# A change to a kernel

A Trainium2 kernel in raw Bass. Each change is traced through the code before it is run; then its result is given, and at the end why.

## The inputs

From the reference program:

~~~python
kernel_name = 'mk_gnn_ffn_d1_gnn_r8_44c12b'
~~~

The reference program's inputs, by name, type and shape:

~~~text
x: float32 [6250, 256]
src: int32 [106250]
dst: int32 [106250]
edge_type_400: int32 [106250]
L0_gnn_rel1: float32 [400, 256]
L0_gnn_W_in1: float32 [256, 256]
L0_gnn_W_out1: float32 [256, 256]
L0_gnn_W_loop1: float32 [256, 256]
L0_gnn_b1: float32 [256]
L0_gnn_rel2: float32 [400, 256]
L0_gnn_W_in2: float32 [256, 256]
L0_gnn_W_out2: float32 [256, 256]
L0_gnn_W_loop2: float32 [256, 256]
L0_gnn_b2: float32 [256]
L0_gnn_res: float32 [1]
L0_gnn_mu_w: float32 [256, 256]
L0_gnn_mu_b: float32 [256]
L0_ffn_Wr: float32 [256, 8]
L0_ffn_br: float32 [8]
L0_ffn_W1: float32 [8, 256, 512]
L0_ffn_b1: float32 [8, 512]
L0_ffn_W2: float32 [8, 512, 256]
L0_ffn_b2: float32 [8, 256]
L0_ffn_gamma: float32 [256]
L0_ffn_beta: float32 [256]
~~~

## The kernel

This version passes the check below. Parts that the changes do not touch are left out, as marked.

~~~python
from contextlib import ExitStack
import concourse.bass as bass
from concourse import mybir
ALU = mybir.AluOpType
# ... lines 5 to 11 stand in the diff
ds = bass.ds
P = 128
NODES, DIM = 6250, 256
DC = DIM // P
CHUNK = 2 * P
CHUNKS = -(-NODES // CHUNK)
NODES_PAD = CHUNKS * CHUNK
EDGES = 106250
HALF = EDGES // 2
GROUP = 4
RING = 16
GROUPS_IN_RING = RING // GROUP
TILES_HALF = -(-HALF // (P * RING)) * RING
TILES = 2 * TILES_HALF
GROUPS = TILES // GROUP
STEPS = TILES // RING
WIN = 64
HOT_ACT = 2
WINDOWS = -(-NODES // WIN)
ACC_W = NODES_PAD
# ... lines 32 to 40 stand in the diff
assert 0 < REST and 2 * REST <= P
HID = 512
HC = HID // P
EXPERTS = 8
# ... lines 45 to 49 left out
def wait_past(eng, sem, value):
    if not isinstance(value, int) or value > 0:
        eng.wait_ge(sem, value)
def wait_apart(eng, sem, value, passed):
    if not isinstance(value, int) or value > 0:
        eng.wait_ge(sem, value)
        eng.sem_inc(passed, 1)
# ... lines 57 to 74 left out
class Scope:
# ... lines 76 to 82 left out
    def sb(self, name, shape, dt=F32):
        return self.ctx.enter_context(self.nc.sbuf_tensor(f"{self.name}_{name}", shape, dt))
    def ps(self, name, shape, dt=F32):
        return self.ctx.enter_context(self.nc.psum_tensor(f"{self.name}_{name}", shape, dt))
    def sem(self, name):
        self.sems.append(self.nc.alloc_semaphore(f"{self.name}_{name}"))
        return self.sems[-1]
def rows_of(dram, c):
    return dram[ds(c * CHUNK, CHUNK), :].rearrange("(j p) d -> p j d", p=P)
def product(pe, out, a, b, first=True, last=True):
# ... lines 93 to 105 stand in the diff
        gmin = group_max[:, 0]
        gmax = group_max[:, 1]
        half_at = s.sb("half_at", [P, GROUPS])
        acc_at = s.sb("acc_at", [P, GROUPS])
        span = s.sb("span", [P, GROUPS])
# ... lines 111 to 115 left out
        mv = s.sb("mv", [P, BUFS, 2, 2])
        rstd = s.sb("rstd", [P, BUFS, 2])
# ... lines 118 to 125 stand in the diff
        zeroed = s.sem("zeroed")
        chain = s.sem("chain")
# ... lines 128 to 136 left out
        passed = s.sem("passed")
        block = ctx.enter_context(nc.Block())
# ... lines 139 to 145 stand in the diff
                wait_past(sp, emb_done, c + 1 - BUFS)
                sp.dma_start(x_rows[:, b], rows_of(x, c)).then_inc(x_in[b], 16)
            def store(c, b, n):
                sp.wait_ge(emb_done, c + 1)
                sp.dma_start(rows_of(emb, c), e_rows[:, b]).then_inc(stored[b], 16)
                sp.wait_ge(copied, c + 1)
                sp.dma_start(emb_t[ds(c, 1)].rearrange("o p f -> p (o f)"),
                             e_t[:, b].rearrange("p k n -> p (k n)")).then_inc(stored[b], 16)
# ... lines 154 to 160 stand in the diff
        def _(pool):
            pool.memset(K["ident"][:], 0.0).then_inc(consts, 1)
            pool.memset(K["ones_r"][:].bitcast(F32), 1.0).then_inc(consts, 1)
            pool.iota(K["type_of"][:], [[P, RCHUNKS]], base=0, channel_multiplier=1,
                      allow_small_or_imprecise_dtypes=True).then_inc(consts, 1)
            pool.memset(K["minus_half"][:], -0.5).then_inc(consts, 1)
            pool.memset(K["eps"][:], EPS).then_inc(consts, 1)
            pool.memset(K["zeros"][:], 0.0).then_inc(consts, 1)
            pool.iota(K["node_iota"][:], [[1, WIN]], base=0, channel_multiplier=0,
                      allow_small_or_imprecise_dtypes=True).then_inc(consts, 1)
            pool.iota(half_at[:], [[ACC_W, 2], [0, GROUPS // 2]], base=0, channel_multiplier=0,
                      allow_small_or_imprecise_dtypes=True).then_inc(consts, 1)
# ... lines 173 to 179 stand in the diff
            def inverse_deviation(c, b, n):
                pool.wait_ge(mv_done, 2 * c + 2)
                wait_past(pool, emb_done, c + 1 - BUFS)
                pool.tensor_tensor(rstd[:, b], mv[:, b, :, 1], K["eps"][:], ALU.add).then_inc(rstd_done, 1)
                pool.wait_ge(rstd_done, 2 * c + 1)
                pool.tensor_tensor(rstd[:, b], rstd[:, b], K["minus_half"][:, 0:2], ALU.pow).then_inc(rstd_done, 1)
            over_chunks(pool, (0, inverse_deviation), ring=BUFS)
        @block.vector
        def _(dve):
# ... lines 189 to 200 stand in the diff
            def moments(c, b, n):
                dve.wait_ge(x_in[b], 16 * (n + 1))
# ... lines 203 to 205 left out
                for j in range(2):
                    wait_apart(dve, stats_done, 2 * c + 1 + j, passed)
                    dve.bn_aggr(mv[:, b, j], stats[:, b, j]).then_inc(mv_done, 1)
            def normalize(c, b, n):
# ... lines 210 to 212 left out
                for j in range(2):
                    ins = dve.tensor_scalar(e_rows[:, b, j], x_rows[:, b, j], mv[:, b, j, 0:1],
                                            rstd[:, b, j:j + 1], ALU.subtract, ALU.mult)
                ins.then_inc(emb_done, 1)
            over_chunks(dve, (0, moments), (1, normalize), ring=BUFS)
            dve.wait_ge(reduced, 1)
            dve.wait_ge(consts, 9)
            dve.tensor_tensor(span[:], gmax, gmin, ALU.add).then_inc(chain, 1)
# ... lines 221 to 227 stand in the diff
            dve.tensor_copy(K["acc_at"][:], acc_at[:]).then_inc(chain, 1)
            dve.tensor_reduce(span_max[:], span[:], AX_X, ALU.max).then_inc(chain, 1)
            dve.wait_ge(chain, 12)
            dve.tensor_copy(K["span"][:], span_max[:]).then_inc(chain, 1)
            dve.tensor_scalar(K["type_of"][32:64, FULL:], K["type_of"][32:64, FULL:], -32.0, None,
# ... lines 233 to 238 stand in the diff
            def transpose(c, b, n):
                pe.wait_ge(emb_done, c + 1)
                wait_past(pe, copied, c + 1 - BUFS)
                for k in range(DC):
                    for j in range(2):
                        ins = pe.transpose(tr[b][:, k, j * P:(j + 1) * P],
                                           e_rows[:, b, j, k * P:(k + 1) * P], K["ident"][:])
                ins.then_inc(tr_done, 1)
            over_chunks(pe, (0, transpose), ring=BUFS)
        @block.scalar
        def _(act):
            def copy(c, b, n):
                act.wait_ge(tr_done, c + 1)
                wait_past(act, stored[b], 32 * n)
                act.copy(e_t[:, b], tr[b][:]).then_inc(copied, 1)
            def clear(c, b, n):
# ... lines 255 to 263 stand in the diff
    def turn(i, q):
        for lag, stage in stages:
            step = i + (q - lag) // GROUPS_IN_RING
            g = GROUPS_IN_RING * i + q - lag
            if not isinstance(g, int) or 0 <= g < GROUPS:
                stage(g, (q - lag) % GROUPS_IN_RING, step)
    apart = 2 if rolled else STEPS
    for i in range(apart):
        for q in range(GROUPS_IN_RING):
            turn(i, q)
    if rolled:
        with eng.Fori(apart, STEPS) as i:
            for q in range(GROUPS_IN_RING):
# ... lines 277 to 289 stand in the diff
        m_hi = s.sb("m_hi", [P, 2, GROUP, DIM + 2], F32R)
        m_lo = s.sb("m_lo", [P, 2, GROUP, DIM], F32R)
        sel = s.sb("sel", [P, GROUPS_IN_RING, (GROUP + 1) * WIN], F32R)
        sums_sb = s.sb("sums_sb", [WIN, 2, DIM + 2])
# ... lines 294 to 305 stand in the diff
        hot_act = s.sem("hot_act")
        rel_done = s.sem("rel_done")
        selected = s.sem("selected")
        messages = s.sem("messages")
        hi_done = s.sem("hi_done")
        lo_done = s.sem("lo_done")
        filled = s.sem("filled")
        summed = s.sem("summed")
        sums_copied = s.sem("sums_copied")
        turned = s.sem("turned")
        acc_added = s.sem("acc_added")
        deg_added = s.sem("deg_added")
        win_step = s.sem("win_step")
        win_selected = s.sem("win_selected")
        win_summed = s.sem("win_summed")
        win_added = s.sem("win_added")
# ... lines 322 to 344 stand in the diff
                                            bass.IndirectOffsetOnAxis(ap=at, axis=0)).then_inc(gathered[q], 16)
            over_groups(pool, (0, gather))
        @block.scalar
        def _(act):
            act.dma_start(rel_sb[:, 0:FULL, :], rel[0:FULL * P, :].rearrange("(c p) d -> p c d", p=P))\
               .then_inc(rel_in, 16)
            act.wait_ge(rel_zero, 1)
            for at in (0, 32):
                act.dma_start(rel_sb[at:at + REST, FULL, :], rel[FULL * P:RELS, :]).then_inc(rel_in, 16)
# ... lines 354 to 365 stand in the diff
                    ins = act.activation(hot[:, q % 2, c], hot[:, q % 2, c].bitcast(F32), ACT.Relu,
                                         bias=1.0, scale=-1.0)
                ins.then_inc(hot_act, 1)
            def copy_sums(g, q, i):
                act.wait_ge(summed, g + 1)
                wait_past(act, turned, g - 1)
# ... lines 372 to 380 stand in the diff
            dve.memset(sel[:].bitcast(F32), 0.0).then_inc(filled, 1)
            dve.memset(m_hi[:, :, :, DIM:].bitcast(F32), 0.0).then_inc(filled, 1)
            dve.wait_ge(filled, 2)
            dve.memset(m_hi[:, :, :, DIM:DIM + 1].bitcast(F32), 1.0).then_inc(filled, 1)
# ... lines 385 to 387 left out
            dve.tensor_tensor(rel_lo[:], rel_sb[:, 0:FULL, :], rel_hi[:, 0:FULL, :].bitcast(F32),
                              ALU.subtract).then_inc(rel_split, 1)
# ... lines 390 to 411 stand in the diff
                                         dst.unsqueeze(2).to_broadcast([P, GROUP, WIN]), ALU.is_equal)
            def add(b, base, acc_at, added, counted):
                part = K["acc"][:, ds(acc_at, WIN), :]
                dve.tensor_tensor(part, part, sums_t[b][:, 0:DC, :].rearrange("p k n -> p n k"),
                                  ALU.add).then_inc(added, 1)
                if first:
                    part = K["deg"][:, ds(base, WIN)]
                    dve.tensor_tensor(part, part, sums_t[b][:, DC, :], ALU.add).then_inc(counted, 1)
            def short():
                def one_window(g, q, i):
                    wait_past(dve, summed, g + 1 - GROUPS_IN_RING)
# ... lines 423 to 440 stand in the diff
                    with dve.Fori(0, WINDOWS) as w:
                        dve.wait_ge(win_step, g * (2 * WINDOWS + 1) + 2 * w + 1)
                        dve.tensor_scalar(win_base[:], win_base[:], float(WIN), None, ALU.add).then_inc(win_step, 1)
                        dve.wait_ge(win_step, g * (2 * WINDOWS + 1) + 2 * w + 2)
                        dve.tensor_scalar(shifted[:], K["dst"][:, ds(GROUP * g, GROUP)], win_base[:, 0:1], None,
                                          ALU.subtract).then_inc(win_step, 1)
                        dve.wait_ge(win_step, g * (2 * WINDOWS + 1) + 2 * w + 3)
# ... lines 448 to 454 stand in the diff
                short()
            with dve.Else():
                long()
        @block.tensor
# ... lines 459 to 468 stand in the diff
                            ins = pe.matmul(rg[q % 2][:, t, :], hot[:, q % 2, c, t * P:(t + 1) * P], part[:, c, :],
                                            start=(c == 0 and part is rel_hi), stop=(c == FULL))
                ins.then_inc(rel_done, 1)
            def short():
                def one_window(g, q, i):
                    pe.wait_ge(selected, g + 1)
                    pe.wait_ge(lo_done, g + 1)
                    wait_past(pe, sums_copied, g - 1)
                    for t in range(GROUP):
                        lhs = sel[:, q, t * WIN:t * WIN + P]
                        pe.matmul(sums[q % 2][:], lhs, m_hi[:, q % 2, t, :], start=(t == 0), stop=False)
                        ins = pe.matmul(sums[q % 2][:, 0:DIM], lhs, m_lo[:, q % 2, t, :], start=False,
                                        stop=(t == GROUP - 1))
                    ins.then_inc(summed, 1)
                def turn_over(g, q, i):
                    pe.wait_ge(sums_copied, g + 1)
                    if first:
                        wait_past(pe, deg_added, g - 1)
                    wait_apart(pe, acc_added, g - 1, passed)
                    for k in range(DC):
                        ins = pe.transpose(sums_t[q % 2][:, k, :], sums_sb[:, q % 2, k * P:(k + 1) * P],
                                           K["ident"][0:WIN, 0:WIN])
                    if first:
                        ins = pe.transpose(sums_t[q % 2][:, DC, :],
# ... lines 493 to 499 stand in the diff
                        for part in (m_hi, m_lo):
                            for t in range(GROUP):
                                ins = pe.matmul(sums_t[0][:, k, :], part[:, q % 2, t, k * P:(k + 1) * P],
                                                sel[:, q, t * WIN:(t + 1) * WIN], start=(part is m_hi and t == 0),
                                                stop=(part is m_lo and t == GROUP - 1))
                    if first:
                        for t in range(GROUP):
                            ins = pe.matmul(sums_t[0][:, DC, :], K["ones_r"][:], sel[:, q, t * WIN:(t + 1) * WIN],
                                            start=(t == 0), stop=(t == GROUP - 1))
                    return ins
                def all_windows(g, q, i):
                    wait_apart(pe, lo_done, g + 1, passed)
                    with pe.Fori(0, WINDOWS) as w:
                        pe.wait_ge(win_selected, g * WINDOWS + w + 1)
                        pe.wait_ge(win_added, g * WINDOWS + w + 1)
                        if first:
                            pe.wait_ge(win_deg, g * WINDOWS + w + 1)
# ... lines 517 to 523 stand in the diff
            with pe.Else():
                long()
def phase_dense(nc, K, layer, prev_t, next_t, next_rows, W_in, W_out, W_loop, b, tail=None):
    first = layer == 0
    with ExitStack() as ctx:
        s = Scope(nc, ctx, f"dense{layer}")
        n_mat = 3 if first else 4
# ... lines 531 to 585 left out
        passed = s.sem("passed")
        act_passed = s.sem("act_passed")
        sp_passed = s.sem("sp_passed")
        def sums(h, c):
# ... lines 590 to 596 left out
        block = ctx.enter_context(nc.Block())
# ... lines 598 to 603 left out
        def _(sp):
# ... lines 605 to 610 left out
            if not first:
                sp.dma_start(mub_sb[:], mu_b.partition_broadcast(P)).then_inc(w_in, 16)
                sp.dma_start(K["wr"][:], Wr.rearrange("(c p) e -> p c e", p=P)).then_inc(route_in, 16)
                sp.dma_start(K["br"][:], br.partition_broadcast(P)).then_inc(route_in, 16)
            def load(c, b, n, d, m):
                wait_past(sp, h_done, c + 1 - DEEP)
                sp.dma_start(prev[:, d].rearrange("p k n -> p (k n)"),
                             prev_t[ds(c, 1)].rearrange("o p f -> p (o f)")).then_inc(prev_in[d], 16)
# ... lines 619 to 640 left out
            for k in range(2):
                times = (CHUNKS + 1 - k) // 2
                sp.wait_ge(rows_out[k], 16 * times)
                sp.wait_ge(t_out[k] if first else x2_out[k], 16 * times)
        @block.gpsimd
        def _(pool):
# ... lines 647 to 657 left out
            def add_bias(c, b, n, d, m):
                pool.wait_ge(x_in[b], 16 * (n + 1))
                pool.tensor_tensor(xb[:, b], xb[:, b], mub_sb[:].unsqueeze(1).to_broadcast([P, 2, DIM]),
                                   ALU.add).then_inc(xb_done, 1)
            def inverse_deviation(c, b, n, d, m):
                pool.wait_ge(mv_done, 2 * c + 2)
                wait_past(pool, rows_done, c - 1)
                pool.tensor_tensor(rstd[:, b], mv[:, b, :, 1], K["eps"][:], ALU.add).then_inc(rstd_done, 1)
# ... lines 666 to 679 left out
        def _(dve):
# ... lines 681 to 696 left out
                dve.scalar_tensor_tensor(h_t[:, b], h_t[:, b], K["res"][:, 0:1], prev[:, d], ALU.mult,
                                         ALU.add).then_inc(h_done, 1)
# ... lines 699 to 708 left out
            def normalize(c, b, n, d, m):
# ... lines 710 to 712 left out
                for j in range(2):
                    ins = dve.tensor_scalar(rows[:, b, j], x2[:, b, j], mv[:, b, j, 0:1], rstd[:, b, j:j + 1],
# ... lines 715 to 728 left out
        def _(pe):
            pe.wait_ge(w_split, 2)
            def linear(c, b, n, d, m):
# ... lines 732 to 735 left out
                for o in range(DC):
# ... lines 737 to 740 left out
                    for h in range(2):
                        for k in range(DC):
                            ins = product(pe, lin[b][:, o, :], [v[:, h, k, cols] for v in w],
                                          [v[:, b, h, k] for v in scaled], False, h == 1 and k == DC - 1)
                ins.then_inc(lin_done, 1)
            def to_rows(c, b, n, d, m):
                pe.wait_ge(h_done, c + 1)
                wait_past(pe, rows_done, c - 1)
                for j in range(2):
                    for k in range(DC):
                        ins = pe.transpose(tr[b][:, j, k * P:(k + 1) * P], h_t[:, b, k, j * P:(j + 1) * P],
                                           K["ident"][:])
                ins.then_inc(tr_done, 1)
            def project(c, b, n, d, m):
                pe.wait_ge(h_lo, c + 1)
                wait_past(pe, x2_done, c - 1)
                for j in range(2):
                    for k in range(DC):
                        ins = product(pe, mu[b][:, j, :], [v[:, k, j * P:(j + 1) * P] for v in h_parts],
                                      [v[:, 3, k, :] for v in w], k == 0, k == DC - 1)
                ins.then_inc(mu_done, 1)
            def to_columns(c, b, n, d, m):
                pe.wait_ge(rows_done, c + 1)
                wait_past(pe, cols_hi, c - 1)
                for k in range(DC):
                    for j in range(2):
                        ins = pe.transpose(tr[b][:, k, j * P:(j + 1) * P], rows[:, b, j, k * P:(k + 1) * P],
# ... lines 768 to 829 left out
def phase_ffn(nc, K, x2_dram, xl_dram, W1, b1, W2, b2, gamma, beta, out):
    with ExitStack() as ctx:
        s = Scope(nc, ctx, "ffn")
        U = TOP * HC
        area = K["in_deg"][:]
        used = 0
        def carve(*shape, part):
# ... lines 837 to 840 left out
            at = part[:, used:used + size]
# ... lines 842 to 905 left out
        passed = s.sem("passed")
        block = ctx.enter_context(nc.Block())
        @block.sync
        def _(sp):
            sp.dma_start(affine[:, 0], gamma.partition_broadcast(P)).then_inc(small_in, 16)
            sp.dma_start(affine[:, 1], beta.partition_broadcast(P)).then_inc(small_in, 16)
            sp.wait_ge(top_ready, 1)
            chosen = [sp.value_load(top_i[0:1, k:k + 1], min_val=0, max_val=EXPERTS - 1) for k in range(TOP)]
            for k, e in enumerate(chosen):
                sp.dma_start(w1_raw[:, k], W1[ds(e, 1)].rearrange("o (c p) f -> p (o c) f", p=P)).then_inc(w1_in[k], 16)
                sp.dma_start(b1_sb[:, k], b1[ds(e, 1)].rearrange("o (c p) -> p (o c)", p=P),
                             allow_slow_non_contiguous=True).then_inc(b1_in, 16)
            for k, e in enumerate(chosen):
                sp.dma_start(w2_raw[:, k], W2[ds(e, 1)].rearrange("o (c p) d -> p (o c) d", p=P)).then_inc(experts_in, 16)
                sp.dma_start(b2_sb[:, k], b2[ds(e, 1)].rearrange("o d -> (o d)").partition_broadcast(P)).then_inc(experts_in, 16)
            def load(c, b, n):
                wait_past(sp, o_done, c - 1)
                sp.dma_start(xl[:, b], rows_of(xl_dram, c)).then_inc(rows_in[b], 16)
                sp.dma_start(x2[:, b], rows_of(x2_dram, c)).then_inc(rows_in[b], 16)
            def store(c, b, n):
                sp.wait_ge(o_done, c + 1)
                sp.dma_start(rows_of(out, c), o[:, b]).then_inc(stored[b], 16)
            over_chunks(sp, (0, load), (2, store))
            for k in range(2):
                sp.wait_ge(stored[k], 16 * ((CHUNKS + 1 - k) // 2))
        @block.gpsimd
        def _(pool):
            pool.wait_ge(small_in, 32)
            pool.wait_ge(weighted, 4)
            def add_bias(c, b, n):
                pool.wait_ge(rows_in[b], 32 * (n + 1))
                pool.tensor_tensor(xl[:, b], xl[:, b], affine[:, 2].unsqueeze(1).to_broadcast([P, 2, DIM]),
                                   ALU.add).then_inc(biased, 1)
                pool.tensor_tensor(x2[:, b], x2[:, b], affine[:, 1].unsqueeze(1).to_broadcast([P, 2, DIM]),
                                   ALU.add).then_inc(biased, 1)
            def inverse_deviation(c, b, n):
                pool.wait_ge(mv_done, 2 * c + 2)
                wait_past(pool, z_done, 2 * c - 2)
                pool.tensor_tensor(rstd[:, b], mv[:, b, :, 1], K["eps"][:], ALU.add).then_inc(rstd_done, 1)
                pool.wait_ge(rstd_done, 2 * c + 1)
                pool.tensor_tensor(rstd[:, b], rstd[:, b], K["minus_half"][:, 0:2], ALU.pow).then_inc(rstd_done, 1)
            over_chunks(pool, (0, add_bias), (0, inverse_deviation))
        @block.vector
        def _(dve):
            links = 0
            def link(ins):
                nonlocal links
                links += 1
                ins.then_inc(routed, 1)
# ... lines 955 to 957 left out
            dve.tensor_copy(mean_b, mean[:].unsqueeze(2).to_broadcast([P, DC, P])).then_inc(mean_ready, 1)
# ... lines 959 to 984 left out
            for k in range(TOP):
                dve.tensor_scalar(w2_raw[:, k], w2_raw[:, k], w_top[:, k:k + 1], None, ALU.mult).then_inc(weighted, 1)
            dve.tensor_scalar(affine[:, 2], b2_sb[:, 0], w_top[:, 0:1], None, ALU.mult).then_inc(weighted, 1)
            dve.wait_ge(weighted, 3)
            dve.scalar_tensor_tensor(affine[:, 2], b2_sb[:, 1], w_top[:, 1:2], affine[:, 2], ALU.mult,
                                     ALU.add).then_inc(weighted, 1)
# ... lines 991 to 994 left out
            def low(half):
                def stage(c, b, n):
                    dve.wait_ge(hid_hi, 2 * c + half + 1)
                    at = slice(half * U // 2, (half + 1) * U // 2)
# ... lines 999 to 1001 left out
            def moments(c, b, n):
                dve.wait_ge(down_done, c + 1)
                dve.wait_ge(biased, 2 * c + 2)
                dve.tensor_tensor(y[:, b], down[b][:], xl[:, b], ALU.add).then_inc(y_done, 1)
# ... lines 1006 to 1008 left out
                for j in range(2):
                    wait_apart(dve, stats_done, 2 * c + 1 + j, passed)
                    dve.bn_aggr(mv[:, b, j], stats[:, b, j]).then_inc(mv_done, 1)
            def finish(c, b, n):
                dve.wait_ge(rstd_done, 2 * c + 2)
                for j in range(2):
                    dve.tensor_scalar(y[:, b, j], y[:, b, j], mv[:, b, j, 0:1], rstd[:, b, j:j + 1],
                                      ALU.subtract, ALU.mult).then_inc(z_done, 1)
                dve.wait_ge(z_done, 2 * c + 2)
                dve.tensor_tensor(y[:, b], y[:, b], affine[:, 0].unsqueeze(1).to_broadcast([P, 2, DIM]),
                                  ALU.mult).then_inc(g_done, 1)
                dve.wait_ge(g_done, c + 1)
                wait_past(dve, stored[b], 16 * n)
                dve.tensor_tensor(o[:, b], y[:, b], x2[:, b], ALU.add).then_inc(o_done, 1)
            over_chunks(dve, (2, moments), (0, low(0)), (2, finish), (0, low(1)), (0, w2_low))
        @block.tensor
        def _(pe):
            pe.wait_ge(mean_ready, 1)
            for k in range(DC):
                ins = pe.matmul(route[:, 0:EXPERTS], mean_b[:, k], K["wr"][:, k], start=(k == 0), stop=(k == DC - 1))
            ins.then_inc(logits_done, 1)
            def widen(c, b, n):
                for u in range(U):
                    if isinstance(c, int) and c == 0 and u % HC == 0:
                        pe.wait_ge(w1_lo, u // HC + 1)
                    wait_past(pe, gelu_done, U * c + u - 3)
                    for k in range(DC):
                        ins = product(pe, up[u % 4][:, 0:CHUNK],
                                      [w[:, u // HC, k, (u % HC) * P:(u % HC + 1) * P] for w in w1],
                                      [K["ln_parts"][:, part, ds(c, 1), k].rearrange("p o n -> p (o n)") for part in range(2)],
                                      k == 0, k == DC - 1)
                    ins.then_inc(up_done, 1)
            def narrow(c, b, n):
                pe.wait_ge(hid_lo, 2 * c + 2)
                wait_past(pe, y_done, c - 1)
                if isinstance(c, int) and c == 0:
                    pe.wait_ge(w2_split, 2)
                for j in range(2):
                    for u in range(U):
                        ins = product(pe, down[b][:, j, :], [h[:, b, u, j * P:(j + 1) * P] for h in hid],
                                      [w[:, u // HC, u % HC] for w in w2],
                                      u == 0, u == U - 1)
                ins.then_inc(down_done, 1)
            over_chunks(pe, (0, widen), (1, narrow))
        @block.scalar
        def _(act):
# ... lines 1055 to 1059 left out
            for k in range(TOP):
                act.wait_ge(w1_in[k], 16)
                act.copy(w1[0][:, k], w1_raw[:, k]).then_inc(w1_hi, 1)
            act.wait_ge(b1_in, 16 * TOP)
            def w2_high(c, *place):
                if isinstance(c, int) and c == 0:
                    act.wait_ge(weighted, 2)
                    act.copy(w2[0], w2_raw).then_inc(w2_split, 1)
# ... lines 1068 to 1076 left out
            def high(half):
                def stage(c, b, n):
                    act.wait_ge(gelu_done, U * c + (half + 1) * U // 2)
                    wait_past(act, down_done, c - 1)
                    act.copy(hid[0][:, b, half * U // 2:(half + 1) * U // 2], full[:, half]).then_inc(hid_hi, 1)
                return stage
            over_chunks(act, (0, gelu(0)), (0, high(0)), (0, gelu(1)), (0, high(1)), (0, w2_high))
def build(nc, a, out):
    emb = nc.dram_tensor("emb", [NODES_PAD, DIM], F32, kind="Internal").ap()
    emb_t = nc.dram_tensor("emb_t", [CHUNKS, P, DC * CHUNK], F32, kind="Internal").ap()
# ... lines 1087 to 1093 stand in the diff
        def keep(name, shape, dt=F32):
            K[name] = ctx.enter_context(nc.sbuf_tensor(name, shape, dt))
        for name, shape, alias, alias_shape in (("acc", [P, 2 * ACC_W, DC], "ln_parts", [P, 2, CHUNKS, DC, CHUNK]),
                                                ("deg", [P, ACC_W], "in_deg", [P, ACC_W])):
            at = -(-nc.sbuf_base // 32) * 32
            keep(name, shape)
            K[alias] = nc.alloc_sbuf_tensor_at(alias, alias_shape, F32R, offset=at)
# ... lines 1101 to 1106 stand in the diff
        keep("eps", [P, 2])
        keep("zeros", [P, CHUNK, DC])
        keep("node_iota", [P, WIN])
        keep("res", [P, 1])
# ... lines 1111 to 1125 stand in the diff
                    a["L0_gnn_b2"], (a["x"], a["L0_gnn_mu_w"], a["L0_gnn_mu_b"], x2, xl, a["L0_ffn_Wr"],
                                          a["L0_ffn_br"]))
# ... lines 1128 to 1141 left out
    arrays["src"] = np.ascontiguousarray(by_tiles(arrays["src"], 0).T)
    arrays["edge_type_400"] = by_tiles(arrays["edge_type_400"], 0).reshape(-1)
    arrays["dst"] = np.ascontiguousarray(by_tiles(arrays["dst"], FAR).T)
# ... lines 1145 to 1153 left out
~~~

## The check

Each version is built for the chip and then run in the instruction-level simulator with its race detector on. The run must end, and the outputs must be finite and agree with the reference within bounds. A version can fail by a data race, a semaphore race, a deadlock, NaN or inf, wrong values, a read of memory that it has not written, or a refusal by the build. The simulator fills memory that was never written with NaN and refuses most reads of bytes that still belong to an earlier tile.

## Change 1, to the kernel above

~~~diff
--- before.py
+++ after.py
@@ -5,7 +5,6 @@
 ACT = mybir.ActivationFunctionType
 F32 = mybir.dt.float32
 I32 = mybir.dt.int32
-I16 = mybir.dt.int16
 U32 = mybir.dt.uint32
 F32R = mybir.dt.float32r
 AX_X = mybir.AxisListType.X
@@ -32,9 +31,8 @@
 assert NODES - 1 + WIN <= ACC_W
 FAR = 16384
 RELS = 400
-COPIES = 4
-SHARE = P // COPIES
-PAIR = 2 * GROUP * P
+TYPE_ROWS = GROUPS // 2
+assert TYPE_ROWS <= P
 FULL = RELS // P
 REST = RELS - FULL * P
 RCHUNKS = FULL + 1
@@ -93,13 +91,12 @@
     pe.matmul(out, a[1], b[0], start=first, stop=False)
     pe.matmul(out, a[0], b[1], start=False, stop=False)
     return pe.matmul(out, a[0], b[0], start=False, stop=last)
-def phase_setup(nc, K, x, dst_tiles, src_tiles, res, emb, emb_t, types, types_16):
+def phase_setup(nc, K, x, dst_tiles, src_tiles, res, emb, emb_t, types):
     with ExitStack() as ctx:
         s = Scope(nc, ctx, "set")
         dst_i = s.sb("dst_i", [P, TILES], I32)
         neg = s.sb("neg", [P, TILES])
-        types_i = s.sb("types_i", [P, TILES], I32)
-        types_h = s.sb("types_h", [P, TILES], I16)
+        types_i = s.sb("types_i", [P, 2 * GROUP * P], I32)
         real = s.sb("real", [P, TILES])
         row_max = s.sb("row_max", [P, 2, GROUPS])
         group_max = s.sb("group_max", [P, 2, GROUPS])
@@ -118,8 +115,6 @@
         tr = [s.ps(f"tr{b}", [P, DC, CHUNK]) for b in range(BUFS)]
         dst_in = s.sem("dst_in")
         types_in = s.sem("types_in")
-        types_cast = s.sem("types_cast")
-        types_out = s.sem("types_out")
         res_in = s.sem("res_in")
         src_in = s.sem("src_in")
         consts = s.sem("consts")
@@ -139,7 +134,7 @@
         @block.sync
         def _(sp):
             sp.dma_start(dst_i[:], dst_tiles).then_inc(dst_in, 16)
-            sp.dma_start(types_i[:], types.rearrange("(p k) -> p k", p=P)).then_inc(types_in, 16)
+            sp.dma_start(types_i[0:TYPE_ROWS], types.rearrange("(p k) -> p k", p=TYPE_ROWS)).then_inc(types_in, 16)
             sp.dma_start(K["res"][:], res.partition_broadcast(P)).then_inc(res_in, 16)
             sp.dma_start(K["src"][:], src_tiles).then_inc(src_in, 16)
             def load(c, b, n):
@@ -154,7 +149,6 @@
             over_chunks(sp, (0, load), (3, store), ring=BUFS)
             sp.wait_ge(res_in, 16)
             sp.wait_ge(src_in, 16)
-            sp.wait_ge(types_out, 16 * COPIES)
             for b in range(BUFS):
                 sp.wait_ge(stored[b], 32 * -(-(CHUNKS - b) // BUFS))
         @block.gpsimd
@@ -173,7 +167,7 @@
             pool.wait_ge(consts, 8)
             pool.affine_select(out=K["ident"][:], in_=K["ident"][:], compare_op=ALU.not_equal, fill=1.0,
                                base=0, pattern=[[-1, P]], channel_multiplier=1).then_inc(consts, 1)
-            pool.wait_ge(chain, 5)
+            pool.wait_ge(chain, 6)
             pool.partition_all_reduce(group_max[:].rearrange("p h g -> p (h g)"),
                                       row_max[:].rearrange("p h g -> p (h g)"), P,
                                       bass.bass_isa.ReduceOp.max).then_inc(reduced, 1)
@@ -189,12 +183,12 @@
             dve.wait_ge(dst_in, 16)
             dve.tensor_copy(K["dst"][:], dst_i[:]).then_inc(chain, 1)
             dve.wait_ge(types_in, 16)
-            dve.tensor_copy(types_h[:], types_i[:]).then_inc(types_cast, 1)
+            dve.tensor_copy(K["typ"][0:TYPE_ROWS], types_i[0:TYPE_ROWS]).then_inc(chain, 1)
             dve.wait_ge(chain, 1)
             dve.tensor_scalar(neg[:], K["dst"][:], -1.0, None, ALU.mult).then_inc(chain, 1)
             dve.scalar_tensor_tensor(real[:], K["dst"][:], float(FAR), K["dst"][:],
                                      ALU.is_lt, ALU.mult).then_inc(chain, 1)
-            dve.wait_ge(chain, 3)
+            dve.wait_ge(chain, 4)
             for h, v in enumerate((neg, real)):
                 dve.tensor_reduce(row_max[:, h], v[:].rearrange("p (g t) -> p g t", t=GROUP), AX_X,
                                   ALU.max).then_inc(chain, 1)
@@ -221,7 +215,6 @@
             dve.tensor_tensor(K["dst_rel"][:].rearrange("p (g t) -> p g t", t=GROUP),
                               K["dst"][:].rearrange("p (g t) -> p g t", t=GROUP),
                               gmin.unsqueeze(2).to_broadcast([P, GROUPS, GROUP]), ALU.add).then_inc(chain, 1)
-            dve.tensor_scalar(K["base"][:], gmin, -1.0, None, ALU.mult).then_inc(chain, 1)
             dve.tensor_tensor(acc_at[:], half_at[:], gmin, ALU.subtract).then_inc(chain, 1)
             dve.tensor_copy(K["half_at"][:], half_at[:]).then_inc(chain, 1)
             dve.wait_ge(chain, 10)
@@ -233,6 +226,7 @@
                               ALU.add).then_inc(chain, 1)
             dve.wait_ge(chain, 14)
             dve.tensor_scalar(K["minus_type"][:], K["type_of"][:], -1.0, None, ALU.mult).then_inc(chain, 1)
+            dve.tensor_copy(K["ident_r"][:], K["ident"][:]).then_inc(chain, 1)
         @block.tensor
         def _(pe):
             pe.wait_ge(consts, 9)
@@ -255,9 +249,6 @@
                 for h in range(2):
                     act.copy(K["acc"][:, ds(h * ACC_W + c * CHUNK, CHUNK), :], K["zeros"][:]).then_inc(zeroed, 1)
                 act.copy(K["deg"][:, ds(c * CHUNK, CHUNK)], K["zeros"][:, :, 0]).then_inc(zeroed, 1)
-            act.wait_ge(types_cast, 1)
-            for r in range(COPIES):
-                act.dma_start(types_16[ds(r, 1)].rearrange("o (p k) -> p (o k)", p=P), types_h[:]).then_inc(types_out, 16)
             act.wait_ge(consts, 8)
             over_chunks(act, (0, copy), (0, clear), ring=BUFS)
 def over_groups(eng, *stages, rolled=False):
@@ -277,13 +268,13 @@
                 turn(i, q)
     for t in range(max(lag for lag, _ in stages)):
         turn(STEPS + t // GROUPS_IN_RING, t % GROUPS_IN_RING)
-def phase_edges(nc, K, layer, nodes, rel, types):
+def phase_edges(nc, K, layer, nodes, rel):
     first = layer == 0
     with ExitStack() as ctx:
         s = Scope(nc, ctx, f"edge{layer}")
         rel_hi = s.sb("rel_hi", [P, RCHUNKS, DIM], F32R)
         rel_lo = s.sb("rel_lo", [P, FULL, DIM], F32R)
-        typ = s.sb("typ", [P, GROUPS_IN_RING // 2, 2, GROUP * P], I16)
+        pick = s.sb("pick", [P, P], F32R)
         hot = s.sb("hot", [P, 2, RCHUNKS, GROUP * P], F32R)
         xg = s.sb("xg", [P, RING, DIM])
         rel_sb = xg[:, RING - RCHUNKS:RING, :]
@@ -294,12 +285,15 @@
         shifted = s.sb("shifted", [P, GROUP])
         win_base = s.sb("win_base", [P, 1])
         rg = [s.ps(f"rg{b}", [P, GROUP, DIM]) for b in range(2)]
-        sums = [s.ps(f"sums{b}", [P, DIM + 2]) for b in range(2)]
-        sums_t = [s.ps(f"sums_t{b}", [P, DC + 1, WIN]) for b in range(2)]
+        typ = [s.ps(f"typ{b}", [P, GROUP * P]) for b in range(2)]
+        small = [s.ps(f"small{b}", [P, 512]) for b in range(2)]
+        sums = [v[:, 0:DIM + 2] for v in small]
+        sums_t = [v[:, 512 - (DC + 1) * WIN:].rearrange("p (k n) -> p k n", n=WIN) for v in small]
         rel_zero = s.sem("rel_zero")
         rel_in = s.sem("rel_in")
         rel_split = s.sem("rel_split")
-        typ_in = [s.sem(f"typ_in{b}") for b in range(GROUPS_IN_RING // 2)]
+        picked = s.sem("picked")
+        typ_done = s.sem("typ_done")
         gathered = [s.sem(f"gathered{q}") for q in range(GROUPS_IN_RING)]
         hot_done = s.sem("hot_done")
         distances = s.sem("distances")
@@ -322,23 +316,12 @@
         win_deg = s.sem("win_deg")
         passed = s.sem("passed")
         block = ctx.enter_context(nc.Block())
-        @block.sync
-        def _(sp):
-            def load(g, q, i):
-                if q % 2 == 0:
-                    wait_past(sp, hot_done, g + 2 - GROUPS_IN_RING)
-                    wait_past(sp, hot_act, g + 2 - GROUPS_IN_RING)
-                    for r in range(COPIES):
-                        sp.dma_start(typ[r * SHARE:(r + 1) * SHARE, q // 2].rearrange("p a e -> p (a e)"),
-                                     types[ds(r, 1), ds(g * GROUP * P, PAIR)].rearrange("o e -> (o e)").partition_broadcast(SHARE))\
-                          .then_inc(typ_in[q // 2], 16)
-            over_groups(sp, (0, load))
         @block.gpsimd
         def _(pool):
             def gather(g, q, i):
                 if isinstance(g, int) and g == GROUPS_IN_RING - 1:
                     pool.wait_ge(rel_split, 3)
-                wait_past(pool, lo_done, g + 1 - GROUPS_IN_RING)
+                wait_past(pool, messages, g + 1 - GROUPS_IN_RING)
                 for t in range(GROUP):
                     at = K["src"][:, GROUP * g + t:GROUP * g + t + 1]
                     pool.indirect_dma_start(xg[:, GROUP * q + t, :], None, nodes,
@@ -354,12 +337,12 @@
             def high(g, q, i):
                 act.wait_ge(messages, g + 1)
                 wait_past(act, summed, g - 1)
-                act.copy(m_hi[:, q % 2, :, 0:DIM], xg[:, GROUP * q:GROUP * (q + 1), :]).then_inc(hi_done, 1)
+                act.copy(m_hi[:, q % 2, :, 0:DIM], rg[q % 2][:]).then_inc(hi_done, 1)
             def one_hot(g, q, i):
-                act.wait_ge(typ_in[q // 2], 16 * COPIES * (i + 1))
+                act.wait_ge(typ_done, g + 1)
                 wait_past(act, rel_done, g - 1)
                 for c in range(HOT_ACT):
-                    act.activation(hot[:, q % 2, c], typ[:, q // 2, q % 2], ACT.Abs,
+                    act.activation(hot[:, q % 2, c], typ[q % 2][:], ACT.Abs,
                                    bias=K["minus_type"][:, c:c + 1]).then_inc(distances, 1)
                 for c in range(HOT_ACT):
                     act.wait_ge(distances, HOT_ACT * g + c + 1)
@@ -372,9 +355,9 @@
                 act.copy(sums_sb[:, q % 2], sums[q % 2][0:WIN, :]).then_inc(sums_copied, 1)
             widest = act.value_load(K["span"][0:1, 0:1], min_val=0, max_val=2 * FAR)
             with act.If(widest < WIN):
-                over_groups(act, (4, copy_sums), (0, one_hot), (2, high), rolled=True)
+                over_groups(act, (2, high), (4, copy_sums), (0, one_hot))
             with act.Else():
-                over_groups(act, (0, one_hot), (2, high), rolled=True)
+                over_groups(act, (2, high), (0, one_hot), rolled=True)
         @block.vector
         def _(dve):
             dve.memset(rel_sb[:, FULL, :], 0.0).then_inc(rel_zero, 1)
@@ -390,22 +373,21 @@
             dve.tensor_tensor(rel_hi[32:32 + REST, FULL, :], rel_sb[32:32 + REST, FULL, :],
                               rel_hi[32:32 + REST, FULL, :].bitcast(F32), ALU.subtract).then_inc(rel_split, 1)
             def one_hot(g, q, i):
-                dve.wait_ge(typ_in[q // 2], 16 * COPIES * (i + 1))
+                dve.wait_ge(typ_done, g + 1)
                 wait_past(dve, rel_done, g - 1)
                 for c in range(HOT_ACT, RCHUNKS):
-                    ins = dve.tensor_scalar(hot[:, q % 2, c], typ[:, q // 2, q % 2], K["type_of"][:, c:c + 1], None,
+                    ins = dve.tensor_scalar(hot[:, q % 2, c], typ[q % 2][:], K["type_of"][:, c:c + 1], None,
                                             ALU.is_equal)
                 ins.then_inc(hot_done, 1)
             def message(g, q, i):
                 at = slice(GROUP * q, GROUP * (q + 1))
                 dve.wait_ge(gathered[q], 16 * GROUP * (i + 1))
                 dve.wait_ge(rel_done, g + 1)
-                dve.tensor_tensor(xg[:, at, :], xg[:, at, :], rg[q % 2][:], ALU.mult).then_inc(messages, 1)
+                dve.tensor_tensor(rg[q % 2][:], xg[:, at, :], rg[q % 2][:], ALU.mult).then_inc(messages, 1)
             def low(g, q, i):
                 dve.wait_ge(hi_done, g + 1)
                 wait_past(dve, summed, g - 1)
-                dve.tensor_tensor(m_lo[:, q % 2], xg[:, GROUP * q:GROUP * (q + 1), :],
-                                  m_hi[:, q % 2, :, 0:DIM].bitcast(F32),
+                dve.tensor_tensor(m_lo[:, q % 2], rg[q % 2][:], m_hi[:, q % 2, :, 0:DIM].bitcast(F32),
                                   ALU.subtract).then_inc(lo_done, 1)
             def select(out, dst):
                 return dve.tensor_tensor(out, K["node_iota"][:].unsqueeze(1).to_broadcast([P, GROUP, WIN]),
@@ -423,18 +405,23 @@
                     select(sel[:, q, 0:GROUP * WIN].rearrange("p (t n) -> p t n", n=WIN),
                            K["dst_rel"][:, ds(GROUP * g, GROUP)]).then_inc(selected, 1)
                 def add_window(g, q, i):
-                    base = dve.value_load(K["base"][0:1, ds(g, 1)], min_val=0, max_val=ACC_W - WIN) if first else None
-                    acc_at = dve.value_load(K["acc_at"][0:1, ds(g, 1)], min_val=0, max_val=2 * ACC_W - WIN)
+                    half_at = 0 if g < GROUPS // 2 else ACC_W
+                    acc_at = dve.value_load(K["acc_at"][0:1, ds(g, 1)], min_val=half_at, max_val=half_at + ACC_W - WIN)
                     dve.wait_ge(turned, g + 1)
                     wait_past(dve, acc_added, g)
                     if first:
                         wait_past(dve, deg_added, g)
-                    add(q % 2, base, acc_at, acc_added, deg_added)
-                over_groups(dve, (0, one_hot), (1, one_window), (2, message), (5, add_window), (3, low), rolled=True)
+                    add(q % 2, acc_at - half_at, acc_at, acc_added, deg_added)
+                over_groups(dve, (2, message), (0, one_hot), (1, one_window), (5, add_window), (2, low))
             def long():
                 dve.sem_inc(win_added, 1)
                 if first:
                     dve.sem_inc(win_deg, 1)
+                def pick_row(g, q, i):
+                    if q % 2 == 0:
+                        wait_past(dve, typ_done, g)
+                        dve.tensor_copy(pick[0:TYPE_ROWS], K["ident"][0:TYPE_ROWS, ds(2 * i + q // 2, 1)]
+                                        .to_broadcast([TYPE_ROWS, P])).then_inc(picked, 1)
                 def all_windows(g, q, i):
                     half_at = dve.value_load(K["half_at"][0:1, ds(g, 1)], min_val=0, max_val=ACC_W)
                     dve.memset(win_base[:], -float(WIN)).then_inc(win_step, 1)
@@ -448,7 +435,7 @@
                         select(sel[:, q, 0:GROUP * WIN].rearrange("p (t n) -> p t n", n=WIN), shifted[:]).then_inc(win_selected, 1)
                         dve.wait_ge(win_summed, g * WINDOWS + w + 1)
                         add(0, w * WIN, half_at + w * WIN, win_added, win_deg)
-                over_groups(dve, (0, one_hot), (2, message), (3, low), (3, all_windows), rolled=True)
+                over_groups(dve, (0, pick_row), (2, message), (0, one_hot), (2, low), (3, all_windows), rolled=True)
                 dve.wait_ge(win_added, GROUPS * WINDOWS + 1)
             widest = dve.value_load(K["span"][0:1, 0:1], min_val=0, max_val=2 * FAR)
             with dve.If(widest < WIN):
@@ -459,10 +446,20 @@
         def _(pe):
             pe.wait_ge(rel_split, 3)
             pe.wait_ge(filled, 3)
+            def spread_types(g, q, i):
+                wait_past(pe, hot_done, g - 1)
+                wait_past(pe, hot_act, g - 1)
+                if isinstance(g, int):
+                    row = K["ident_r"][0:TYPE_ROWS, g // 2:g // 2 + 1].to_broadcast([TYPE_ROWS, P])
+                else:
+                    pe.wait_ge(picked, 2 * i + q // 2 + 1)
+                    row = pick[0:TYPE_ROWS, :]
+                pe.matmul(typ[q % 2][:], row, K["typ"][0:TYPE_ROWS, q % 2 * GROUP * P:(q % 2 + 1) * GROUP * P],
+                          start=True, stop=True).then_inc(typ_done, 1)
             def relation_rows(g, q, i):
                 pe.wait_ge(hot_done, g + 1)
                 pe.wait_ge(hot_act, g + 1)
-                wait_past(pe, messages, g - 1)
+                wait_past(pe, lo_done, g - 1)
                 for t in range(GROUP):
                     for c in range(RCHUNKS):
                         for part in (rel_hi, rel_lo) if c < FULL else (rel_hi,):
@@ -493,7 +490,7 @@
                                            sums_sb[:, q % 2, DIM:DIM + 1].to_broadcast([WIN, P]),
                                            K["ident"][0:WIN, 0:WIN])
                     ins.then_inc(turned, 1)
-                over_groups(pe, (1, relation_rows), (3, one_window), (4, turn_over), rolled=True)
+                over_groups(pe, (0, spread_types), (1, relation_rows), (3, one_window), (4, turn_over))
             def long():
                 def sum_window(q):
                     for k in range(DC):
@@ -517,7 +514,7 @@
                         sum_window(q).then_inc(win_summed, 1)
                     pe.wait_ge(win_added, (g + 1) * WINDOWS + 1)
                     pe.sem_inc(summed, 1)
-                over_groups(pe, (1, relation_rows), (3, all_windows), rolled=True)
+                over_groups(pe, (0, spread_types), (1, relation_rows), (3, all_windows), rolled=True)
             widest = pe.value_load(K["span"][0:1, 0:1], min_val=0, max_val=2 * FAR)
             with pe.If(widest < WIN):
                 short()
@@ -1087,7 +1084,6 @@
     h = nc.dram_tensor("h", [NODES_PAD, DIM], F32, kind="Internal").ap()
     h_t = nc.dram_tensor("h_t", [CHUNKS, P, DC * CHUNK], F32, kind="Internal").ap()
     x2 = nc.dram_tensor("x2", [NODES_PAD, DIM], F32, kind="Internal").ap()
-    types_16 = nc.dram_tensor("types_16", [COPIES, TILES * P], I16, kind="Internal").ap()
     xl = nc.dram_tensor("xl", [NODES_PAD, DIM], F32, kind="Internal").ap()
     with ExitStack() as ctx:
         K = {}
@@ -1101,6 +1097,7 @@
             assert nc.sbuf_base == at + 4 * shape[1] * (shape[2] if len(shape) == 3 else 1)
         keep("ident", [P, P])
         keep("ones_r", [P, P], F32R)
+        keep("ident_r", [P, P], F32R)
         keep("type_of", [P, RCHUNKS])
         keep("minus_type", [P, RCHUNKS])
         keep("minus_half", [P, 2])
@@ -1111,15 +1108,15 @@
         keep("node_sums", [P, DC, CHUNKS])
         with ExitStack() as edge_tables:
             for name, shape, dt in (("dst", [P, TILES], F32), ("dst_rel", [P, TILES], F32),
-                                    ("base", [P, GROUPS], I32), ("acc_at", [P, GROUPS], I32),
+                                    ("acc_at", [P, GROUPS], I32),
                                     ("half_at", [P, GROUPS], I32), ("span", [P, 1], I32),
-                                    ("src", [P, TILES], I32)):
+                                    ("src", [P, TILES], I32), ("typ", [P, 2 * GROUP * P], F32R)):
                 K[name] = edge_tables.enter_context(nc.sbuf_tensor(name, shape, dt))
-            phase_setup(nc, K, a["x"], a["dst"], a["src"], a["L0_gnn_res"], emb, emb_t, a["edge_type_400"], types_16)
-            phase_edges(nc, K, 0, emb, a["L0_gnn_rel1"], types_16)
+            phase_setup(nc, K, a["x"], a["dst"], a["src"], a["L0_gnn_res"], emb, emb_t, a["edge_type_400"])
+            phase_edges(nc, K, 0, emb, a["L0_gnn_rel1"])
             phase_dense(nc, K, 0, emb_t, h_t, h, a["L0_gnn_W_in1"], a["L0_gnn_W_out1"], a["L0_gnn_W_loop1"],
                         a["L0_gnn_b1"])
-            phase_edges(nc, K, 1, h, a["L0_gnn_rel2"], types_16)
+            phase_edges(nc, K, 1, h, a["L0_gnn_rel2"])
         keep("wr", [P, DC, EXPERTS])
         keep("br", [P, EXPERTS])
         phase_dense(nc, K, 1, h_t, None, None, a["L0_gnn_W_in2"], a["L0_gnn_W_out2"], a["L0_gnn_W_loop2"],
~~~

### Trace

**Step 1. The diff, hunk by hunk.**
- Constants: `I16`, `COPIES`, `SHARE`, `PAIR` go; `TYPE_ROWS = GROUPS // 2` comes.
- Setup: `types_i` becomes [P, 1024]. `types_h`, `types_cast`, `types_out` and the DRAM copies go. `K["typ"]` is written, the `chain` waits are renumbered, `K["base"]` goes, `K["ident_r"]` is written.
- Edges, memory: SBUF `typ` goes, `pick` comes. PSUM gains `typ[2]`. `sums` and `sums_t` become views of `small[2]`.
- Edges, sync: the sync block and `typ_in` go; `typ_done` and `picked` come.
- Pool: the gather waits on `messages` instead of `lo_done`.
- ACT and DVE: messages stay in `rg`, one-hots read PSUM `typ`, the lags change, and the short branch is unrolled.
- PE: `spread_types` is added, and `relation_rows` waits on `lo_done`.
- Build: `types_16` is removed, and the tables `typ` and `ident_r` are added.

**Step 2. Sizes and type layout.** 53125 / 2048 rounds up to 26, so TILES_HALF = 416, TILES = 832, GROUPS = 208, STEPS = 52 and TYPE_ROWS = 104. The type list has 106496 = 104 * 1024 entries. Row r holds groups 2r and 2r+1. `spread_types` uses column g // 2 of the identity and half q % 2 of the row. Group 207 takes row 103, second half, which is correct. Only rows 0:104 are read, and `tensor_copy(K["typ"][0:TYPE_ROWS], ...)` writes all of them. One 1.0 times an integer below 400 gives the type back.

**Step 3. `chain`.** dst copy 1, typ copy 2, neg 3, real 4, two reduces 5 and 6. The pool waits for 6. Then span 7, dst_rel 8, acc_at 9, half_at 10, and the wait is for 10. Next come 11 and 12 with a wait for 12, then span 13 and type_of 14 with a wait for 14. `wait_ge(chain, 1)` follows two increments, but both are DVE's, whose queue is strict FIFO, so 1 is the dst copy. `ident_r` reads `ident` after `consts` 9. The numbering holds.

**Step 4. SBUF in the edge phase.** Kept tensors: 128000 for acc and deg, 1536 for the three [P, P] matrices, about 2556 for the small ones. Tables: 3 * 3328 + 2 * 832 + 4 + 4096 = 15748. Phase: 4096 + 3072 + 512 + 16384 + 16384 + 8256 + 8192 + 5120 + 2064 + 20 = 64100. The sum is about 211940, and about 212200 with 32-byte rounding. The limit is about 208 KiB, so it fits. Dense layer 0 grows by 3776 bytes; its allocations are left out.

**Step 5. PSUM space.** `rg` takes 2 * 2 banks, `typ` 2 and `small` 2, which is 8 of 8. `sums` uses columns 0:258 and `sums_t` 320:512, so the bytes are disjoint, but they now share a bank.

**Step 6. Does a start flag destroy a sum?** The eight matmuls of `one_window` are issued together, and the transposes come in a later stage. No accumulation is open when another `start` clears the bank's bits, so the values survive.

**Step 7. Message buffers.** `message(g)` writes `rg[g % 2]`, ACT `high` waits `messages` g+1, and `low` waits `hi_done` g+1. The next PE writer, `relation_rows(g+2)`, waits `lo_done` g+1. `xg` is last read by `message`, and the gather waits `messages` g-3 for the group four back. The `rel_sb` alias is covered by `rel_split` 3 at g = 3. Each DVE instruction has one PSUM input, and the output of `message` in PSUM is fp32. These are legal and ordered.

**Step 8. Deadlock in the short branch?** DVE turn T needs `rel_done` T-1 (PE turn T-1), `typ_done` T+1 (first in PE turn T) and `turned` T-4 (PE turn T-1). PE turn T-1 needs `lo_done` T-3 (DVE turn T-2), `hot_done` T-1 (DVE turn T-2) and `sums_copied` T-4 (ACT turn T-1). ACT turn T-1 needs `messages` T-2 (DVE turn T-1) and `typ_done` T (PE turn T-1, first stage). `low(T-2)` needs `high(T-2)`, the first stage of ACT turn T. No cycle appears. At the end the lag-5 add runs in five tail turns and `turn_over` in four, so all 208 groups close.

**Step 9. `small` between PE and DVE.** Is the DVE read of group g-2 finished before PE writes group g into the same bank? Take g = 10, bank `small[0]`. PE `one_window(10)` runs in PE turn 13. It waits `selected` 11 (DVE turn 11), `lo_done` 11 (DVE turn 12) and `sums_copied` 9 (an ACT event). Earlier in that turn, `spread_types(13)` waits `hot_done` 12 and `relation_rows(12)` waits `hot_done` 13, both from DVE turn 12 or before. `turn_over(8)` in PE turn 12 waited only `acc_added` 7, which is `add_window(6)`. `add_window(8)` runs in DVE turn 13 and reads `sums_t[0]` in `small[0]`. It waits `turned` 9, from PE turn 12. Neither side waits for the other: `wait_apart(pe, acc_added, g - 1, passed)` stands in `turn_over(10)`, after the matmuls. PE writes all 128 partitions and DVE reads all 128, so bank and quadrants coincide. The two `small` tiles repeat every two groups, so this recurs through the run.

**Step 10. What that overlap means.** The Trainium skill's PSUM page says that a TensorE write and a VectorE read in one bank and quadrant collide even at disjoint columns, and that guarding must be by bank and quadrant. Before the change the two views were separate PSUM tensors.

**Step 11. ACT against DVE.** Both `one_hot` stages wait only `typ_done` g+1 and `rel_done` g-1, then read `typ[q % 2][:]`. Nothing orders the two reads of that bank. The same page counts ScalarE-read with VectorE-read as a collision. This starts at group 0, since the readers were released by one matmul. Likewise ACT `copy_sums(10)` waits `summed` 11 and may read `small[0]` beside `add_window(8)`.

**Step 12. Remaining places.** `acc_at - half_at` gives the window base, and `half_at` switches to ACC_W at g = 104, as the iota does. In the long branch `picked` reaches 2 * i + q // 2 + 1 as PE expects, and `pick` is rewritten only after `typ_done` g. Unrolling makes 208 `value_load` calls; how the builder gives out registers is not visible, so nothing is rested on it.

**Step 13. Weighing.** Counts, layout, space and progress hold, and the bytes of every pair of accesses are either disjoint or ordered. What remains is three unordered meetings of two engines in one PSUM bank: `typ` from the first group, `small` between PE and DVE, and `small` between ACT and DVE. The first is released to both readers at once. The forecast is a bank conflict reported as a race. The doubt is whether the detector works by bank or only by bytes; by bytes alone the version would pass.

Verdict before the run: it fails with a data race (chance of passing: 42 in 100).

### Result

The version failed with a data race.

~~~text
PsumBankConflict: PSUM bank conflict (core 0): Activation READ(edge0_typ0) and the earlier DVE READ(edge0_typ0) both use PSUM bank 4, partitions 0-31, and nothing orders them: the earlier instruction is DVE instruction #175 and engine Activation is only synchronized with DVE instructions through #173.
Prior Instruction I-6676 : DVE TensorScalarPtr out=[dt.float32r@edge0_hot_set+1536:[[4096, 128], [1, 512]]] in=[dt.float32@edge0_typ0_set:[[512, 128], [1, 512]], dt.float32@type_of_set+3:[[4, 128], [1, 1]]] op0=AluOpType.is_equal reverse0=False op1=AluOpType.bypass reverse1=False apply_transpose=False is_tensor_scalar_addr=False is_scalar_tensor_tensor=False is_tensor_tensor_scan=False negate_second_output=False  update:S[edge0_hot_done]++1
Current Instruction I-3569 : ACT Activation wait:S[edge0_typ_done]>=1 out=[dt.float32r@edge0_hot_set:[[4096, 128], [1, 512]]] in=[dt.float32@edge0_typ0_set:[[512, 128], [1, 512]], dt.float32@minus_type_set:[[4, 128], [1, 1]], 1, 0] func=ActivationFunctionType.Abs  update:S[edge0_distances]++1
~~~

## Trying a fix

Step 11 found it: for group 0, ACT instruction I-3569 and DVE instruction I-6676 (#175) both read `edge0_typ0`, bank 4, while Activation knows DVE only through #173. Step 9's unordered `small` meetings are the same slip; `one_window` must wait for the adds two groups back.

~~~diff
--- before.py
+++ after.py
@@ -341,4 +341,5 @@
             def one_hot(g, q, i):
                 act.wait_ge(typ_done, g + 1)
+                act.wait_ge(hot_done, g + 1)
                 wait_past(act, rel_done, g - 1)
                 for c in range(HOT_ACT):
@@ -471,4 +472,7 @@
                     pe.wait_ge(selected, g + 1)
                     pe.wait_ge(lo_done, g + 1)
+                    wait_past(pe, acc_added, g - 1)
+                    if first:
+                        wait_past(pe, deg_added, g - 1)
                     wait_past(pe, sums_copied, g - 1)
                     for t in range(GROUP):
~~~

`hot_done` g+1 puts both DVE reads of `typ` before ACT's. The `acc_added` and `deg_added` waits put `add_window(g-2)` before `one_window(g)`, and through `summed` before `copy_sums(g)`. The new risk is a deadlock, but PE turn T then needs only DVE turn T's add, which rests on `spread_types(T)` and PE turn T-1. No space changes. A hidden later fault is the main doubt. Chance of passing: 82 in 100.

The patched version passed the check.

The pass confirms that, in the branch that the run took, both additions leave a legal order without deadlock. The patched version was not run on a chip, and no run tested the `one_window` waits alone. The patch cures the fault. It gives up the overlap of ACT's and DVE's `typ` reads, and that of `one_window(g)` with `add_window(g-2)`, neither of which the bank rule allows. "PE turn T then needs only DVE turn T's add" is false: `turn_over` also waits for `copy_sums(T-4)` in ACT turn T.

## Why change 1 failed

The rule is in the message and in the Trainium skill's PSUM page: two engines may not use one bank and quadrant unordered, two reads included. Before the change `typ` lay in SBUF, where no bank rule applies. That page measured `PSUM_COLLISION` and mostly wrong data for ScalarE-read against VectorE-read, so results on a chip can be wrong when reads overlap. This kernel on a chip: not run.

The trace in hindsight. The forecast was right. Step 11 decided it with the `typ` pair at group 0, the very one reported. Its second example is false: "`copy_sums(10)` ... may read `small[0]` beside `add_window(8)`". In ACT turn 14 `high(12)` comes first and waits for `messages` 13. DVE's `message(12)` is in turn 14, after `add_window(8)` in turn 13. Only the last two pairs, 206 with 204 and 207 with 205, lack that cover, since no later `high` runs.

Step 9's PE-against-DVE conflict on `small` recounts correctly, but no run reported it. The patched version closes it with the waits in `one_window`, and the tail pairs too, since `copy_sums` waits for `summed`.

Step 13 says that "the bytes of every pair of accesses are either disjoint or ordered". That is false for the `typ` pair: both engines read the same 512 columns unordered, which is no race by bytes only because both are reads. Step 13's doubt is settled: the detector works by bank and counts two reads. Step 12 left register supply open, and rested nothing on it; the patched version, just as unrolled, built and passed.

To carry over. When an operand shared by two engines moves from SBUF to PSUM, or two PSUM tensors are merged into one bank, list every pair of accesses by two engines to one bank and quadrant, reads included, and find the wait that orders each pair. Check the last groups separately, where waits borrowed from other stages stop.
